# A change to a kernel

A Trainium2 kernel in raw Bass. Each change is traced through the code before it is run; then its result is given, and at the end why.

## The inputs

From the reference program:

~~~python
kernel_name = 'mk_perceiver_d1_seqx_r2_09b28c'
~~~

The reference program's inputs, by name, type and shape:

~~~text
x: float32 [8, 128, 512]
ctx_1024: float32 [8, 2048, 512]
L0_xattn_Wq: float32 [512, 512]
L0_xattn_Wk: float32 [512, 512]
L0_xattn_Wv: float32 [512, 512]
L0_xattn_Wo: float32 [512, 512]
L0_xattn_bo: float32 [512]
L0_attn_wq: float32 [512, 1024]
L0_attn_wk_down: float32 [512, 64]
L0_attn_wv_down: float32 [512, 64]
L0_attn_wk_up: float32 [32, 128]
L0_attn_wv_up: float32 [32, 128]
L0_attn_wo: float32 [1024, 512]
L0_ffn_Wg: float32 [512, 8]
L0_ffn_Wu: float32 [8, 512, 1024]
L0_ffn_Wd: float32 [8, 1024, 512]
L0_ffn_W1: float32 [512, 1024]
L0_ffn_W2: float32 [1024, 512]
~~~

## The kernel

This version passes the check below. Parts that the changes do not touch are left out, as marked.

~~~python
from contextlib import ExitStack
import concourse.bass as bass
from concourse import mybir
F32 = mybir.dt.float32
F32R = mybir.dt.float32r
U32 = mybir.dt.uint32
ALU = mybir.AluOpType
ACT = mybir.ActivationFunctionType
AX_X = mybir.AxisListType.X
P = 128
EPS = 1e-5
B, T, D = 8, 128, 512
# ... lines 13 to 16 left out
E, F = 8, 1024
MAX_TILES = B * T // P + (2 * B * T - E) // P + E
ROWS = MAX_TILES + 2
DC = D // P
# ... lines 21 to 26 left out
AHEAD = 1
CH = 8
def weight_chunk(up, down, i):
    if i < DC:
        return up[:, i, :]
    return down[:, 2 * (i - DC):2 * (i - DC) + 2, :].rearrange("p f n -> p (f n)")
def weight_source(up_ap, down_ap, i):
    if i < DC:
        return up_ap[i * P:(i + 1) * P, :]
    return down_ap[2 * (i - DC) * P:2 * (i - DC + 1) * P, :].rearrange("(f p) n -> p f n", p=P)
def raw_chunk(raw_u, raw_d, i):
    if i < DC:
        return raw_u[:, i, :]
    return raw_d[:, 2 * (i - DC):2 * (i - DC) + 2, :]
def cross_attention(nc, x_ap, ctx_ap, wq_ap, wk_ap, wv_ap, wxo_ap, q_dram, o_dram, rows_dram, wxo, wxo_in):
    with ExitStack() as ctx:
        def sb(name, shape, dt):
            return ctx.enter_context(nc.sbuf_tensor(name, shape, dt))
        def sem(name):
            return ctx.enter_context(nc.semaphore(name))
        wk = sb("wk", [P, 2, DC, D], F32R)
        wv = sb("wv", [P, 2, DC, D], F32R)
# ... lines 49 to 52 left out
        vt = sb("vt", [P, MT, D], F32)
        qa = sb("qa", [P, XH, T], F32R)
        qb = sb("qb", [P, XH, T], F32R)
# ... lines 56 to 59 left out
        one = sb("one", [P, 1], F32)
# ... lines 61 to 69 left out
        x_all = probs[:, :, :].rearrange("p a (b d) -> p (a b) d", d=D)
# ... lines 71 to 73 left out
        zero = pT_flat[:, 1, M - D:M]
# ... lines 75 to 104 left out
        raw_in = [sem("raw_in0"), sem("raw_in1")]
        hi_done = sem("hi_done")
# ... lines 107 to 127 left out
        HT = HB * T
# ... lines 129 to 133 left out
        def _(sp):
            def load_ctx(b, k, slot):
                sp.dma_start(stage[:, slot], ctx_ap[bass.ds(b, 1), k // 2, :, 2 * (k % 2):2 * (k % 2) + 2, :]
                             .rearrange("o p c m -> (o p) c m")).then_inc(raw_in[slot], 16)
            def load_weight(raw, ap, i, count):
                sp.dma_start(raw[:, 2 * i:2 * i + 2, :], ap[2 * i * P:(2 * i + 2) * P, :].rearrange("(c p) n -> p c n", p=P)) \
# ... lines 140 to 145 left out
            sp.dma_start(x_all[:, 0:HB], x_ap[0:HB].rearrange("b t d -> t b d")).then_inc(x_in[0], 16)
            for k in range(2, 4):
                sp.wait_ge(first_split, k - 1)
                load_ctx(0, k, k % 2)
            sp.dma_start(wq, wq_ap.rearrange("(c p) n -> p c n", p=P)).then_inc(wq_in, 16)
            sp.dma_start(x_all[:, HB:B], x_ap[HB:B].rearrange("b t d -> t b d")).then_inc(x_in[1], 16)
            for k in range(4, LB):
                sp.wait_ge(split_done, k - 1)
                load_ctx(0, k, k % 2)
            sp.wait_ge(zero_ok, 1)
            for n in range(B * T // P, ROWS):
                sp.dma_start(rows_dram[n], zero).then_inc(zeroed, 16)
            sp.dma_start(wxo[:, :, :], wxo_ap.rearrange("(c p) n -> p c n", p=P)).then_inc(wxo_in, 16)
            with sp.Fori(1, B) as b:
                for k in range(LB):
                    sp.wait_ge(split_done, b * LB + (k - 1))
                    load_ctx(b, k, k % 2)
            sp.wait_ge(zeroed, 16 * (ROWS - B * T // P))
            sp.wait_ge(wxo_in, 16)
        @block.gpsimd
        def _(pool):
            for count in (s_done, exp_done, pT_even, pT_odd, r_copied, on_done, o_stored):
                pool.sem_inc(count, AHEAD)
            pool.sem_inc(split_done, 2)
            pool.memset(one[:, :], 1.0).then_inc(ident_ok, 1)
# ... lines 171 to 173 left out
            pool.affine_select(out=ident[:, :], in_=ident[:, :], compare_op=ALU.not_equal, fill=1.0, base=0,
                               pattern=[[-1, P]], channel_multiplier=1).then_inc(ident_ok, 1)
            pool.wait_ge(ident_ok, 4)
            def split(hi, lo, raw, done, before):
                nc.gpsimd.tensor_tensor(hi, raw, one[:, 0:1].unsqueeze(2).broadcast_to([P, 2, QT]),
                                        ALU.mult).then_inc(hi_done, 1)
                pool.wait_ge(hi_done, before + 1)
                nc.gpsimd.tensor_tensor(lo, raw, hi, ALU.subtract).then_inc(done, 1)
            def split_ctx(b, k):
# ... lines 183 to 185 left out
                pool.wait_ge(raw_in[k % 2], b * (16 * LB // 2) + 16 * (k // 2 + 1))
# ... lines 187 to 203 left out
            with pool.Fori(1, B) as b:
# ... lines 205 to 207 left out
        def _(pe):
# ... lines 209 to 241 left out
            def batch(b, opening):
                def scores(h):
                    for j in range(4):
                        if h == 0:
                            pe.wait_ge(k_lo, b * (NQ * PAIRS) + ((NQ - 1) * PAIRS + j + 1))
                        else:
                            pe.wait_ge(exp_done, AHEAD + b * (2 * XH) + (2 * (h - 1) + j // 2 + 1))
# ... lines 249 to 253 left out
                pe.wait_ge(exp_done, AHEAD + b * (2 * XH))
# ... lines 255 to 286 left out
                def transposes(h):
                    e = h % 2
                    for j in range(4):
                        if j % 2 == 0:
                            pe.wait_ge(exp_done, AHEAD + b * (2 * XH) + (2 * h + j // 2 + 1))
# ... lines 292 to 294 left out
                        elif n == 2:
                            pe.wait_ge(r_copied, b + AHEAD)
                        else:
                            h3, j3 = (n - 3) // 4, (n - 3) % 4
                            pe.wait_ge((pT_even, pT_odd)[h3 % 2], AHEAD + b * MT + (4 * (h3 // 2) + j3 + 1))
# ... lines 300 to 303 left out
                def values(p, part):
                    if p == 0 and part == 0:
                        pe.wait_ge(on_done, AHEAD + b)
                        pe.wait_ge(v_copied, (b + 1) * MT)
                    pe.wait_ge(pT_even, AHEAD + b * MT + (4 * p + 2 * (part + 1)))
                    pe.wait_ge(pT_odd, AHEAD + b * MT + (4 * p + 2 * (part + 1)))
# ... lines 310 to 335 left out
            with pe.Fori(1, B) as b:
                batch(b, False)
        @block.scalar
        def _(act):
            act.sem_inc(proj_done, 2 * GQ)
            for i in range(2):
# ... lines 342 to 344 left out
                act.wait_ge(raw_in[i], 16)
# ... lines 346 to 357 left out
            def load_queries(b):
                for w, dst in enumerate((qa, qb)):
                    d = dst[:, :, :].bitcast(F32).rearrange("p (h e) t -> p h e t", e=2)
                    for e in range(2):
                        for to in range(2):
                            act.dma_start(d[to * XD:(to + 1) * XD, :, e, :],
                                          q_dram[w, :, e * XD:(e + 1) * XD, bass.ds(b * T, T)]
                                          .rearrange("h p t -> p h t")).then_inc(q_in, 16)
            def batch(b, opening):
# ... lines 367 to 372 left out
                if not opening:
                    act.wait_ge(s_done, AHEAD + b * (2 * XH))
# ... lines 375 to 401 left out
                if opening:
                    act.wait_ge(zeroed, 16 * (ROWS - B * T // P))
# ... lines 404 to 409 left out
                act.wait_ge(on_done, AHEAD + b + 1)
                act.dma_start(o_dram[bass.ds(b, 1)].rearrange("o p h t -> (o p) h t"), on[:, :, :]) \
                    .then_inc(o_stored, 16)
            batch(0, True)
            with act.Fori(1, B) as b:
                batch(b, False)
            act.wait_ge(o_stored, AHEAD + 16 * B)
        @block.vector
        def _(dve):
# ... lines 419 to 426 left out
            def statistics(half):
# ... lines 428 to 436 left out
                nc.vector.tensor_scalar(rstd[:, half * HB:(half + 1) * HB], mv[:, half * HB:(half + 1) * HB, 1], EPS,
                                        None, ALU.add).then_inc(bn_done, 1)
            def normalise(half):
                dve.wait_ge(rstd_done, half + 1)
                for n in range(half * HB, (half + 1) * HB):
                    nc.vector.tensor_scalar(x_all[:, n, :], x_all[:, n, :], mv[:, n, 0:1], rstd[:, n:n + 1],
                                            ALU.subtract, ALU.mult).then_inc(xn_done, 1)
            def copy_xT(n):
# ... lines 445 to 448 left out
                nc.vector.tensor_copy(xnT[:, :, i * T:(i + 1) * T], spare[i % 2].rearrange("p (c t) -> p c t", c=DC)) \
# ... lines 450 to 455 left out
            def batch(b, opening):
# ... lines 457 to 481 left out
                def maxes(h):
                    for j in range(2):
                        dve.wait_ge(s_done, AHEAD + b * (2 * XH) + (2 * h + j + 1))
# ... lines 485 to 487 left out
                    nc.vector.tensor_scalar(nmax[:, h:h + 1], smax[:, h, 0:1], smax[:, h, 1:2], -X_SCALE,
                                            ALU.max, ALU.mult).then_inc(nmax_done, 1)
# ... lines 490 to 497 left out
                dve.wait_ge(exp_done, AHEAD + (b + 1) * (2 * XH))
                nc.vector.tensor_tensor(rtot[:, :], rsum[:, :, 0], rsum[:, :, 1], ALU.add).then_inc(sum_done, 1)
# ... lines 500 to 502 left out
                dve.wait_ge(o_stored, AHEAD + b * 16)
# ... lines 504 to 507 left out
                dve.wait_ge(r_copied, b + (AHEAD + 1))
                nc.vector.tensor_tensor(on[:, :, :], ps_o[:, :, :], on[:, :, :], ALU.mult).then_inc(on_done, 1)
            batch(0, True)
            with dve.Fori(1, B) as b:
                batch(b, False)
def self_attention(nc, x_ap, bo_ap, wxo, wxo_in, wq_ap, wkd_ap, wvd_ap, wku_ap, wvu_ap, wo_ap, wg_ap, up_ap, down_ap,
                   o_dram, rows_dram, x2, xn3, logits, raw_u, raw_d, hu, hd, raw_in, hi_done, one):
    with ExitStack() as ctx:
        def sb(name, shape, dt=F32):
            return ctx.enter_context(nc.sbuf_tensor(name, shape, dt))
        def sem(name):
            return ctx.enter_context(nc.semaphore(name))
# ... lines 520 to 522 left out
        wo = sb("wo2", [P, SH, D])
# ... lines 524 to 528 left out
        wqlT = sb("wqlT", [P, SKV, D])
        wql = sb("wql", [P, DC, SKV, RL])
        wol = sb("wol", [P, SKV, D])
        wg = sb("wg", [P, DC, E])
        bo = sb("bo", [P, D])
# ... lines 534 to 538 left out
        hold = sb("hold", [P, 1])
        o_in = sb("o_in", [P, B, PAIRS, P])
        xnT = sb("xnT", [P, B, DC, T])
        qlT = sb("qlT", [P, SKV, B * T])
        vl = sb("vl", [P, B, SKV * LAT])
        sm = sb("sm", [P, 2, SKV, REP, T])
        pT = sb("pT2", [P, SKV, REP, T])
        uT = sb("uT", [P, SKV, T])
# ... lines 547 to 554 left out
        wqT = qlT[:, :, :].rearrange("p g (a n) -> p (g a) n", n=D)
# ... lines 556 to 614 left out
        def copy(ins, name):
            ins.then_inc(copied[PLACE[name][0]], 1)
# ... lines 617 to 622 left out
        consts = sem("consts")
# ... lines 624 to 640 left out
        def _(sp):
            sp.dma_start(bo[:, :], bo_ap.rearrange("(a n) -> a n", a=1).broadcast_to([P, D])).then_inc(bo_in, 16)
            for i, ap in enumerate((wku_ap, wvu_ap)):
                sp.dma_start(wup[:, i, :], ap).then_inc(wup_in, 16)
            sp.wait_ge(x_got[1], 16)
            sp.dma_start(wq[:, :, :], wq_ap.rearrange("(c p) n -> p c n", p=P)).then_inc(wq_in, 16)
            for w, ap in ((wkd, wkd_ap), (wvd, wvd_ap)):
                sp.dma_start(w[:, :, :], ap.rearrange("(c p) n -> p c n", p=P)).then_inc(wkv_in, 16)
            sp.dma_start(wo[:, :, :], wo_ap.rearrange("(c p) n -> p c n", p=P)).then_inc(wo_in, 16)
            sp.dma_start(wg[:, :, :], wg_ap.rearrange("(c p) n -> p c n", p=P)).then_inc(wg_in, 16)
            for i in range(CH):
                sp.dma_start(raw_chunk(raw_u, raw_d, i), weight_source(up_ap[0], down_ap[0], i)) \
                    .then_inc(raw_in[i], 16)
            sp.wait_ge(xn_done, 2 * B)
            sp.dma_start(rows_dram[0:B].rearrange("s t d -> t s d"), xn3[:, :, :]).then_inc(xn3_stored, 16)
            sp.wait_ge(xn3_stored, 16)
            for i in range(CH):
                sp.wait_ge(raw_in[i], 16)
        @block.gpsimd
        def _(pool):
            pool.memset(mhalf[:, :], -0.5).then_inc(consts, 1)
            pool.memset(ident[:, :], 0.0).then_inc(consts, 1)
            pool.memset(mask[:, :], 0.0).then_inc(consts, 1)
            pool.memset(one[:, :], 1.0).then_inc(one_set, 1)
            pool.wait_ge(consts, 3)
            pool.affine_select(out=ident[:, :], in_=ident[:, :], compare_op=ALU.not_equal, fill=1.0, base=0,
                               pattern=[[-1, P]], channel_multiplier=1).then_inc(consts, 1)
            pool.affine_select(out=mask[:, :], in_=mask[:, :], compare_op=ALU.is_ge, fill=-(2.0 ** 100), base=0,
                               pattern=[[-1, P]], channel_multiplier=1).then_inc(consts, 1)
            pool.wait_ge(bo_in, 16)
            for s in range(B):
                pool.wait_ge(x_got[s // HB], 16)
                nc.gpsimd.tensor_tensor(x2[:, s, :], x2[:, s, :], bo[:, :], ALU.add).then_inc(xb_done, 1)
# ... lines 674 to 678 left out
            for s in range(B):
# ... lines 680 to 683 left out
                pool.wait_ge(raw_in[s], 16)
                nc.gpsimd.tensor_tensor(weight_chunk(hu, hd, s), weight_chunk(raw_u, raw_d, s),
                                        one[:, 0:1].broadcast_to([P, F]), ALU.mult).then_inc(hi_done, 1)
        @block.tensor
        def _(pe):
# ... lines 689 to 696 left out
            def cross_out(s):
# ... lines 698 to 700 left out
                fill(accumulate(bank(name), [(o_in[:, s, p, :], wxo[:, p, :]) for p in range(PAIRS)]), name)
            def turn_norm(name, s, wait):
                await_empty(pe, name)
                pe.wait_ge(xn_done, wait)
                transpose_all(name, [xn3[:, s, c * P:(c + 1) * P] for c in range(DC)])
# ... lines 706 to 756 left out
            def scores(s):
                half = s // HB
                for g in range(SKV):
# ... lines 760 to 765 left out
                    fill(nc.tensor.matmul(bank(name), qlT[:, g, s * T:(s + 1) * T], kl[:, s % HB, g, :],
                                          start=False, stop=True), name)
            def attend(s):
# ... lines 769 to 774 left out
                for g in range(SKV):
                    await_copied(pe, f"pT{s}{g}")
                    for r in range(REP):
                        mm = nc.tensor.matmul(bank(f"u{s}")[r * LAT:(r + 1) * LAT, g * T:(g + 1) * T],
# ... lines 779 to 785 left out
            def gate(s):
                await_empty(pe, f"lg{s}")
                await_copied(pe, f"x3T{s}")
                fill(accumulate(bank(f"lg{s}")[:, 0:E], [(x3T[:, s % 2, c, :], wg[:, c, :]) for c in range(DC)]),
# ... lines 790 to 793 left out
            pe.wait_ge(consts, 5)
# ... lines 795 to 847 left out
        def _(act):
# ... lines 849 to 858 left out
            def spread_keys(half, g):
                name = f"kl{half}{g}"
                await_filled(act, name)
                for r in range(REP):
                    rows = slice(r * LAT, (r + 1) * LAT)
                    ins = nc.scalar.activation(kl[rows, :, g, r * T:(r + 1) * T],
                                               bank(name)[rows, :].rearrange("p (s t) -> p s t", s=HB), ACT.Copy)
                copy(ins, name)
            def exps(s):
                par = s % 2
                for g in range(SKV):
                    act.wait_ge(nmx_done, s * SKV + (g + 1))
                    for r in range(REP):
                        ins = nc.scalar.activation(sm[:, par, g, r, :], bank(f"sc{s}{g}")[:, r * T:(r + 1) * T],
                                                   ACT.Exp, bias=nmx[:, par, g, r:r + 1], scale=S_SCALE,
                                                   accum_out=sums[:, par, g, r:r + 1])
                    copy(ins, f"sc{s}{g}")
            for n, (a, b) in enumerate(((0, 1), (1, HB), (HB, B))):
                act.dma_start(o_in[:, a:b], o_dram[a:b].rearrange("s p h t -> p s h t")).then_inc(o_got[n], 16)
                if n < 2:
                    seqs = slice(n * HB, (n + 1) * HB)
                    act.dma_start(x2[:, seqs, :], x_ap[seqs].rearrange("s t d -> t s d")).then_inc(x_got[n], 16)
            act.wait_ge(consts, 5)
# ... lines 882 to 906 left out
            for g in range(SKV):
                take(f"ql0{g}", qlT[:, g, 0:HB * T])
            exps(0)
            exps(1)
            for s in range(B):
# ... lines 912 to 914 left out
                if s == 2:
                    for g in range(SKV):
                        take(f"ql1{g}", qlT[:, g, HB * T:B * T])
# ... lines 918 to 927 left out
        def _(dve):
            steps = [0]
            def link(ins):
                steps[0] += 1
                ins.then_inc(dve_step, 1)
                dve.wait_ge(dve_step, steps[0])
# ... lines 934 to 943 left out
            def add(name, s):
                par = s % 2
                await_filled(dve, name)
                copy(nc.vector.tensor_tensor(x2[:, s, :], bank(name), x2[:, s, :], ALU.add), name)
                await_copied(dve, name)
                nc.vector.memset(hold[:, :], 0.0)
                link(nc.vector.bn_stats(stats[:, par, :], x2[:, s, :]))
                nc.vector.memset(hold[:, :], 0.0)
                link(nc.vector.bn_aggr(mv[:, par, :], stats[:, par, :]))
                nc.vector.tensor_scalar(rstd[:, par, :], mv[:, par, 1:2], EPS, None, ALU.add).then_inc(var_done, 1)
            def norm(s, n):
                par = s % 2
                dve.wait_ge(rstd_done, n + 1)
                nc.vector.tensor_scalar(xn3[:, s, :], x2[:, s, :], mv[:, par, 0:1], rstd[:, par, :], ALU.subtract,
                                        ALU.mult).then_inc(xn_done, 1)
            def maxes(s):
                par = s % 2
                for g in range(SKV):
                    await_filled(dve, f"sc{s}{g}")
                    link(nc.vector.tensor_reduce(mx[:, par, g, :], bank(f"sc{s}{g}")
                                                 .rearrange("p (r t) -> p r t", r=REP), AX_X, ALU.max))
                    nc.vector.tensor_scalar(nmx[:, par, g, :], mx[:, par, g, :], -S_SCALE, None, ALU.mult) \
                        .then_inc(nmx_done, 1)
            def normalise(s):
                par = s % 2
                for g in range(SKV):
                    await_copied(dve, f"sc{s}{g}")
                    link(nc.vector.reciprocal(inv[:, par, g, :], sums[:, par, g, :]))
                    t = sm[:, par, g]
                    nc.vector.tensor_tensor(t, t, inv[:, par, g, :].unsqueeze(2).broadcast_to([P, REP, T]),
                                            ALU.mult).then_inc(p_done, 1)
            for s in range(B):
                dve.wait_ge(xb_done, s + 1)
                add(f"out{s}", s)
                if s:
                    norm(s - 1, s - 1)
            norm(B - 1, B - 1)
            maxes(0)
            maxes(1)
            normalise(0)
            for s in range(B):
                take(f"pT{s}1", pT[:, 1])
                take(f"u{s}", uT[:, :, :])
                if s + 1 < B:
                    normalise(s + 1)
                add(f"wo{s}", s)
                if s == 2:
                    norm(s, B + s)
                if s + 2 < B:
                    maxes(s + 2)
                if s != 2:
                    norm(s, B + s)
                if s >= HB:
                    await_filled(dve, f"lg{s - HB}")
                    copy(nc.vector.tensor_copy(logits[:, s - HB, :], bank(f"lg{s - HB}")[:, 0:E]), f"lg{s - HB}")
# ... lines 999 to 1005 stand in the diff
        def sem(name):
            return ctx.enter_context(nc.semaphore(name))
        FC = F // P
        NT = B * T // P
        NH = F // 512
        hu = [hu0, sb("hu1", [P, DC, F], F32R)]
        hd = [hd0, sb("hd1", [P, FC, D], F32R)]
        lu = [sb(f"lu{i}", [P, DC, F], F32R) for i in range(2)]
        ld = [sb(f"ld{i}", [P, FC, D], F32R) for i in range(2)]
        ident = sb("ident3", [P, P])
        before = sb("before", [P, P])
        ones = sb("ones3", [P, P])
        row, y, g = room[:, 0, :], room[:, 1, :], room[:, 2:4, :]
        rowT_h = sb("rowT_h", [P, DC, P], F32R)
# ... lines 1020 to 1027 stand in the diff
        lmax = sb("lmax", [P, NT])
        den = sb("den", [P, NT])
        rden = sb("rden3", [P, NT])
        top = sb("top", [P, NT, 8])
        index = sb("index", [P, NT, 8], U32)
        index_f = sb("index_f", [P, NT, 2])
        weight = sb("weight", [P, NT, 2])
        hit = sb("hit", [P, 2, NT, E])
        both = sb("both", [P, NT, E])
        rank = sb("rank", [P, NT, E])
        earlier = sb("earlier", [P, NT + 1, E])
        full = sb("full", [P, E, NT - 1])
        n_tiles = sb("n_tiles", [P, E])
        first = sb("first", [P, E + 1])
        first_i = sb("first_i", [P, E + 1], U32)
        slot = sb("slot", [P, 2, NT])
        slot_i = sb("slot_i", [P, 2, NT], U32)
        up_ps = ctx.enter_context(nc.psum_tensor("up_ps", [P, NH, 512], F32))
        gT_ps = ctx.enter_context(nc.psum_tensor("gT_ps", [P, NH, 4, P], F32))
        down_ps = ctx.enter_context(nc.psum_tensor("down_ps", [P, D], F32))
        rowT_ps = ctx.enter_context(nc.psum_tensor("rowT_ps", [P, DC, P], F32))
        rank_ps = ctx.enter_context(nc.psum_tensor("rank_ps", [P, NT, E], F32, ))
        total_ps = ctx.enter_context(nc.psum_tensor("total_ps", [P, 512], F32))
        consts = sem("consts3")
        route = sem("route")
        e_done = sem("e_done")
        hits_done = sem("hits_done")
        counted = sem("counted")
        slots_done = sem("slots_done")
        firsts_done = sem("firsts_done")
        rows_sent = sem("rows_sent")
        row_in = sem("row_in")
        rowT_done = sem("rowT_done")
        rowTh_done = sem("rowTh_done")
        rowTl_done = sem("rowTl_done")
        up_done = sem("up_done")
        gelu_done = sem("gelu_done")
        gT_done = sem("gT_done")
        gTh_done = sem("gTh_done")
        gTl_done = sem("gTl_done")
# ... lines 1068 to 1076 stand in the diff
            lo = eng.value_load(first_i[0:1, bass.ds(e, 1)], min_val=NT, max_val=MAX_TILES)
            hi = eng.value_load(first_i[0:1, bass.ds(e + 1, 1)], min_val=NT + 1, max_val=MAX_TILES)
            return lo, hi
        @block.sync
        def _(sp):
            def load_raw(s):
                for i in range(CH):
# ... lines 1084 to 1116 stand in the diff
                    pool.indirect_dma_start(
# ... lines 1118 to 1137 stand in the diff
                pe.wait_ge(row_in, n * 16 + 16)
                pe.wait_ge(rowTh_done, n + AHEAD)
                pe.wait_ge(rowTl_done, n + AHEAD)
                for c in range(DC):
                    mm = nc.tensor.transpose(rowT_ps[:, c, :], row[:, c * P:(c + 1) * P], ident[:, :])
                mm.then_inc(rowT_done, 1)
            def turn_hidden(t, n):
                pe.wait_ge(gelu_done, t * 2 + (n + 1))
                pe.wait_ge(gTl_done, t * 2 + (n + 2 * AHEAD - 1))
                for i in range(4):
                    mm = nc.tensor.transpose(gT_ps[:, n, i, :], g[:, n, i * P:(i + 1) * P], ident[:, :])
                mm.then_inc(gT_done, 1)
            def tile(t, par, chunks):
                wu, wd, ru, rd = hu[par], hd[par], lu[par], ld[par]
                pe.wait_ge(hi_done, chunks + DC)
                for n in range(NH):
                    cols = slice(n * 512, (n + 1) * 512)
                    if n == 0:
                        pe.wait_ge(rowTh_done, t + (AHEAD + 1))
                    for c in range(DC):
                        nc.tensor.matmul(up_ps[:, n, :], rowT_h[:, c, :], wu[:, c, cols], start=(c == 0), stop=False)
                    if n == 0:
                        pe.wait_ge(rowTl_done, t + (AHEAD + 1))
                    for c in range(DC):
                        nc.tensor.matmul(up_ps[:, n, :], rowT_l[:, c, :], wu[:, c, cols], start=False, stop=False)
                for n in range(NH):
                    cols = slice(n * 512, (n + 1) * 512)
                    for c in range(DC):
                        if n == 0:
                            pe.wait_ge(lo_done, chunks + (c + 1))
                        mm = nc.tensor.matmul(up_ps[:, n, :], rowT_h[:, c, :], ru[:, c, cols], start=False,
                                              stop=(c == DC - 1))
                    mm.then_inc(up_done, 1)
                turn_hidden(t, 0)
                turn(t + 1)
                turn_hidden(t, 1)
                pe.wait_ge(hi_done, chunks + CH)
                pe.wait_ge(y_copied, t + AHEAD)
                for f in range(FC):
                    if f % 4 == 0:
                        pe.wait_ge(gTh_done, t * 2 + (f // 4 + 1))
                    nc.tensor.matmul(down_ps[:, :], gT_h[:, f, :], wd[:, f, :], start=(f == 0), stop=False)
                for f in range(FC):
                    if f % 4 == 0:
                        pe.wait_ge(gTl_done, t * 2 + (f // 4 + 2 * AHEAD + 1))
                    nc.tensor.matmul(down_ps[:, :], gT_l[:, f, :], wd[:, f, :], start=False, stop=False)
                for f in range(FC):
                    if f % 2 == 0:
# ... lines 1186 to 1192 stand in the diff
            pe.wait_ge(hits_done, 1)
            nc.tensor.matmul(rank_ps[:, :, :], before[:, :], both[:, :, :], start=True, stop=True)
            nc.tensor.matmul(total_ps[:, 0:NT * E], ones[:, :], both[:, :, :], start=True, stop=True) \
                .then_inc(counted, 1)
            with pe.Fori(2, NT) as t:
                tile(t, 0, 0)
            pe.wait_ge(firsts_done, 1)
            with pe.Fori(0, E // 2) as j:
                for k in range(2):
                    with pe.Fori(*bounds(pe, j * 2 + k)) as t:
                        tile(t, 1 - k, j * (2 * CH) + CH * (k + 1))
        @block.scalar
        def _(act):
            def load_row(n):
                act.dma_start(row[:, :], rows_dram[bass.ds(n, 1)].rearrange("o p d -> (o p) d")).then_inc(row_in, 16)
# ... lines 1208 to 1216 stand in the diff
                    if i == DC and first is not None:
                        act.wait_ge(down_done, first)
                    nc.scalar.activation(weight_chunk(hu[s % 2], hd[s % 2], i), weight_chunk(raw_u, raw_d, i), ACT.Copy) \
                        .then_inc(hi_done, 1)
            def tile(t, before_load=None):
                for n in range(NH):
                    act.wait_ge(up_done, t * 2 + (n + 1))
                    nc.scalar.activation(g[:, n, :], up_ps[:, n, :], ACT.Gelu).then_inc(gelu_done, 1)
                for n in range(NH):
                    act.wait_ge(gT_done, t * 2 + (n + 1))
                    nc.scalar.activation(gT_h[:, 4 * n:4 * n + 4, :], gT_ps[:, n], ACT.Copy).then_inc(gTh_done, 1)
                round_row(t + 1)
                if before_load:
                    before_load()
                load_row(t + 2)
            act.sem_inc(rowTh_done, AHEAD)
            act.dma_start(row[:, :], rows_dram[0]).then_inc(row_in, 16)
            round_row(0)
            load_row(1)
            act.wait_ge(route, 2)
            nc.scalar.activation(probs[:, :, :], probs[:, :, :], ACT.Exp).then_inc(e_done, 1)
            for t in range(2):
                tile(t)
            round_weights(1, None)
            with act.Fori(2, NT - 2) as t:
                tile(t)
            tile(NT - 2, lambda: act.wait_ge(rows_sent, 16 * 2 * NT))
            tile(NT - 1)
            act.wait_ge(firsts_done, 1)
            for e in range(E):
# ... lines 1247 to 1255 stand in the diff
            def link(ins):
                steps[0] += 1
                ins.then_inc(route, 1)
                dve.wait_ge(route, steps[0])
            def row_rest(n):
                dve.wait_ge(rowTh_done, n + (AHEAD + 1))
                nc.vector.tensor_tensor(rowT_l[:, :, :], rowT_ps[:, :, :], rowT_h[:, :, :], ALU.subtract) \
                    .then_inc(rowTl_done, 1)
            def hidden_rest(t):
                for n in range(NH):
                    dve.wait_ge(gTh_done, t * 2 + (n + 1))
                    nc.vector.tensor_tensor(gT_l[:, 4 * n:4 * n + 4, :], gT_ps[:, n], gT_h[:, 4 * n:4 * n + 4, :],
                                            ALU.subtract).then_inc(gTl_done, 1)
            def add_shared(t):
                dve.wait_ge(down_done, t + 1)
                x2t = x2[:, bass.ds(t, 1), :].rearrange("p o d -> p (o d)")
                nc.vector.tensor_tensor(x2t, down_ps[:, :], x2t, ALU.add).then_inc(y_copied, 1)
            def spread(ap):
                return ap.unsqueeze(2).broadcast_to([P, NT, E])
            dve.sem_inc(rowTl_done, AHEAD)
            dve.sem_inc(gTl_done, 2 * AHEAD)
            dve.sem_inc(y_copied, AHEAD)
# ... lines 1278 to 1284 stand in the diff
                                        weight_chunk(hu[0], hd[0], i), ALU.subtract).then_inc(lo_done, 1)
            hidden_rest(0)
            row_rest(1)
            add_shared(0)
            dve.wait_ge(e_done, 1)
            link(nc.vector.tensor_reduce(den[:, :], probs[:, :, :], AX_X, ALU.add))
            link(nc.vector.reciprocal(rden[:, :], den[:, :]))
            link(nc.vector.tensor_tensor(probs[:, :, :], probs[:, :, :], spread(rden[:, :]), ALU.mult))
            for t in range(NT):
                last = nc.vector.max(top[:, t, :], probs[:, t, :])
            link(last)
            for t in range(NT):
# ... lines 1297 to 1303 stand in the diff
            nc.vector.tensor_tensor(both[:, :, :], hit[:, 0], hit[:, 1], ALU.add).then_inc(hits_done, 1)
            link(nc.vector.tensor_tensor(den[:, :], top[:, :, 0], top[:, :, 1], ALU.add))
# ... lines 1306 to 1311 stand in the diff
            row_rest(2)
            add_shared(1)
            dve.wait_ge(counted, 1)
            for t in range(NT):
                link(nc.vector.tensor_tensor(earlier[:, t + 1, :], total_ps[:, t * E:(t + 1) * E], earlier[:, t, :],
                                             ALU.add))
            link(nc.vector.tensor_tensor(full[:, :, :], earlier[:, NT, :].unsqueeze(2).broadcast_to([P, E, NT - 1]),
                                         thr[:, :].unsqueeze(1).broadcast_to([P, E, NT - 1]), ALU.is_gt))
            link(nc.vector.tensor_reduce(n_tiles[:, :], full[:, :, :], AX_X, ALU.add))
            for e in range(E):
                link(nc.vector.tensor_scalar(first[:, e + 1:e + 2], n_tiles[:, e:e + 1], first[:, e:e + 1], 1.0,
                                             ALU.add, ALU.add))
            nc.vector.tensor_copy(first_i[:, :], first[:, :]).then_inc(firsts_done, 1)
            link(nc.vector.tensor_tensor(rank[:, :, :], rank_ps[:, :, :], earlier[:, 0:NT, :], ALU.add))
            link(nc.vector.scalar_tensor_tensor(out=rank[:, :, :], in0=first[:, 0:E].unsqueeze(1)
                                                .broadcast_to([P, NT, E]), scalar=float(P), in1=rank[:, :, :],
                                                op0=ALU.mult, op1=ALU.add))
            for k in range(2):
                link(nc.vector.tensor_tensor(hit[:, k], hit[:, k], rank[:, :, :], ALU.mult))
                link(nc.vector.tensor_reduce(slot[:, k, :], hit[:, k], AX_X, ALU.add))
            nc.vector.tensor_copy(slot_i[:, :, :], slot[:, :, :]).then_inc(slots_done, 1)
            with dve.Fori(2, NT) as t:
                hidden_rest(t)
                row_rest(t + 1)
                add_shared(t)
            dve.wait_ge(firsts_done, 1)
            with dve.Fori(0, E) as e:
                with dve.Fori(*bounds(dve, e)) as t:
# ... lines 1340 to 1357 stand in the diff
        wxo_in = ctx.enter_context(nc.semaphore("wxo_in"))
        cross_attention(nc, x, ctx_t, xq, xk, xv, xo, q_dram, o_dram, rows_dram, wxo, wxo_in)
        x2 = ctx.enter_context(nc.sbuf_tensor("x2", [P, B, D], F32))
        xn3 = ctx.enter_context(nc.sbuf_tensor("xn3", [P, B, D], F32))
        logits = ctx.enter_context(nc.sbuf_tensor("logits", [P, B, E], F32))
        raw_u = ctx.enter_context(nc.sbuf_tensor("raw_u", [P, DC, F], F32))
        raw_d = ctx.enter_context(nc.sbuf_tensor("raw_d", [P, F // P, D], F32))
        hu = ctx.enter_context(nc.sbuf_tensor("hu0", [P, DC, F], F32R))
        hd = ctx.enter_context(nc.sbuf_tensor("hd0", [P, F // P, D], F32R))
        one = ctx.enter_context(nc.sbuf_tensor("one2", [P, 1], F32))
        raw_in = [ctx.enter_context(nc.semaphore(f"raw_in_w{i}")) for i in range(CH)]
# ... lines 1369 to 1375 stand in the diff
    from concourse import mybir as _mybir
    from concourse.bass_utils import run_bass_kernel_spmd as _run
    a = {k: _np.asarray(v) for k, v in inputs.items()}
    ctx_t = a["ctx_1024"].reshape(B, NQ, QT, DC, P).transpose(0, 1, 4, 3, 2)
    laid = [
        ("x", a["x"]), ("ctx", ctx_t), ("xq", a["L0_xattn_Wq"]), ("xk", a["L0_xattn_Wk"]),
        ("xv", a["L0_xattn_Wv"]), ("xo", a["L0_xattn_Wo"]), ("xbo", a["L0_xattn_bo"]),
        ("sq", a["L0_attn_wq"]), ("skd", a["L0_attn_wk_down"]), ("svd", a["L0_attn_wv_down"]),
        ("sku", a["L0_attn_wk_up"]), ("svu", a["L0_attn_wv_up"]), ("so", a["L0_attn_wo"]),
        ("gate", a["L0_ffn_Wg"]),
        ("up", _np.concatenate([a["L0_ffn_W1"][None], a["L0_ffn_Wu"]])),
        ("down", _np.concatenate([a["L0_ffn_W2"][None], a["L0_ffn_Wd"]])),
    ]
    nc = _bacc.Bacc("TRN2", target_bir_lowering=False, num_devices=1, dynamic_dma_scratch_size=4096)
    arrays, args = {}, []
    for name, v in laid:
        v = _np.ascontiguousarray(v)
        arrays[f"in_{name}_dram"] = v
        args.append(nc.dram_tensor(f"in_{name}_dram", v.shape, _mybir.dt.from_np(v.dtype), kind="ExternalInput").ap())
    args.append(nc.dram_tensor("out_0_dram", (B, T, D), _mybir.dt.float32, kind="ExternalOutput").ap())
# ... lines 1396 to 1398 left out
~~~

## The check

Each version is built for the chip and then run in the instruction-level simulator with its race detector on. The run must end, and the outputs must be finite and agree with the reference within bounds. A version can fail by a data race, a semaphore race, a deadlock, NaN or inf, wrong values, a read of memory that it has not written, or a refusal by the build. The simulator fills memory that was never written with NaN and refuses most reads of bytes that still belong to an earlier tile. The race detector takes semaphore waits and drains, with what follows from them, as order. Queue order serves between TensorE's matmuls and transposes, except in the row-tile case below; on another engine it does not order a compute instruction's write after an earlier compute instruction's read, whatever the distance. It also counts as data races, when nothing orders them, two engines on one PSUM bank and 32-partition quadrant, reads included; two matmuls from different row tiles of one tiling mode into one bank and quadrant; and two Pool instructions in which different Q7 cores both read or both write the same 16 partitions, the cores being counted from each operand's start partition. A wait on an engine's compute instruction covers its earlier compute instructions. Most reads of SBUF or PSUM bytes last written under another tensor's name are refused, padding included.

## Change 1, to the kernel above

~~~diff
--- before.py
+++ after.py
@@ -999,7 +999,7 @@
             for s in range(4, B):
                 await_filled(dve, f"lg{s}")
                 copy(nc.vector.tensor_copy(logits[:, s, :], bank(f"lg{s}")[:, 0:E]), f"lg{s}")
-def experts(nc, room, up_ap, down_ap, out_ap, rows_dram, x2, xn3, logits, raw_u, raw_d, hu0, hd0, raw_in, hi_done, one):
+def experts(nc, room, up_ap, down_ap, out_ap, rows_dram, meta_dram, x2, xn3, logits, raw_u, raw_d, hu0, hd0, raw_in, hi_done, one):
     with ExitStack() as ctx:
         def sb(name, shape, dt=F32):
             return ctx.enter_context(nc.sbuf_tensor(name, shape, dt))
@@ -1020,8 +1020,12 @@
         rowT_l = sb("rowT_l", [P, DC, P], F32R)
         gT_h = sb("gT_h", [P, FC, P], F32R)
         gT_l = sb("gT_l", [P, FC, P], F32R)
-        picked = [xn3, raw_u[:, :, :].rearrange("p c (h d) -> p (c h) d", d=D)]
+        token = sb("token", [P, NT])
+        tags = sb("tags", [P, 2, NT, 2])
+        pad = sb("pad", [P, MAX_TILES, 2])
         hold = sb("hold3", [P, 1])
+        target = sb("target", [P, 1], U32)
+        tag = sb("tag", [P, MAX_TILES + 1, 2])
         iota = sb("iota", [P, E])
         thr = sb("thr", [P, NT - 1])
         probs = sb("probs3", [P, NT, E])
@@ -1068,9 +1072,10 @@
         down_done = sem("down_done")
         lo_done = sem("lo_done")
         y_copied = sem("y_copied")
-        y_stored = sem("y_stored")
-        got = [sem(f"got{t}") for t in range(NT)]
-        mixed = sem("mixed")
+        tags_set = sem("tags_set")
+        padded = sem("padded")
+        tags_in = sem("tags_in")
+        added = sem("added")
         out_stored = sem("out_stored")
         block = ctx.enter_context(nc.Block())
         def bounds(eng, e):
@@ -1084,33 +1089,53 @@
                     sp.wait_ge(lo_done, CH * (s - 1) + i + 1)
                     sp.dma_start(raw_chunk(raw_u, raw_d, i), weight_source(up_ap[s], down_ap[s], i)) \
                         .then_inc(raw_in[i], 16)
-            for s in range(1, E + 1):
+            def store_out(t):
+                sp.wait_ge(y_copied, t + (AHEAD + 1))
+                sp.dma_start(out_ap[t], x2[:, t, :]).then_inc(out_stored, 16)
+            sp.wait_ge(tags_set, 1)
+            sp.dma_start(meta_dram.rearrange("(p r) w -> p r w", p=P), pad[:, :, :]).then_inc(padded, 16)
+            load_raw(1)
+            for t in range(NT - 2):
+                store_out(t)
+            load_raw(2)
+            for t in range(NT - 2, NT):
+                store_out(t)
+            sp.wait_ge(added, 16 * 2 * NT)
+            sp.dma_start(tag[:, 0:MAX_TILES, :], meta_dram.rearrange("(r p) w -> p r w", p=P)).then_inc(tags_in, 16)
+            for s in range(3, E + 1):
                 load_raw(s)
-            for t in range(NT):
-                sp.wait_ge(mixed, 2 * (t + 1))
-                sp.dma_start(out_ap[t], x2[:, t, :]).then_inc(out_stored, 16)
             sp.wait_ge(out_stored, 16 * NT)
         @block.gpsimd
         def _(pool):
-            pool.sem_inc(y_stored, 16 * (NT - 1))
             pool.memset(ident[:, :], 0.0).then_inc(consts, 1)
             pool.memset(before[:, :], 0.0).then_inc(consts, 1)
             pool.memset(ones[:, :], 1.0).then_inc(consts, 1)
             pool.memset(hold[:, :], 0.0).then_inc(consts, 1)
+            pool.iota(token[:, :], pattern=[[P, NT]], base=0, channel_multiplier=1,
+                      allow_small_or_imprecise_dtypes=True).then_inc(consts, 1)
             pool.iota(iota[:, :], pattern=[[1, E]], base=0, channel_multiplier=0,
                       allow_small_or_imprecise_dtypes=True).then_inc(consts, 1)
             pool.iota(thr[:, :], pattern=[[P, NT - 1]], base=P, channel_multiplier=0,
                       allow_small_or_imprecise_dtypes=True).then_inc(consts, 1)
-            pool.wait_ge(consts, 6)
+            pool.wait_ge(consts, 7)
             pool.affine_select(out=ident[:, :], in_=ident[:, :], compare_op=ALU.not_equal, fill=1.0, base=0,
                                pattern=[[-1, P]], channel_multiplier=1).then_inc(consts, 1)
             pool.affine_select(out=before[:, :], in_=before[:, :], compare_op=ALU.is_ge, fill=1.0, base=0,
                                pattern=[[-1, P]], channel_multiplier=1).then_inc(consts, 1)
-            def weights_rest(s):
-                for i in range(CH):
+            def weights_rest(s, chunks):
+                for i in chunks:
                     pool.wait_ge(hi_done, s * CH + (i + 1))
                     nc.gpsimd.tensor_tensor(weight_chunk(lu[s % 2], ld[s % 2], i), weight_chunk(raw_u, raw_d, i),
                                             weight_chunk(hu[s % 2], hd[s % 2], i), ALU.subtract).then_inc(lo_done, 1)
+            def add_rows(t):
+                pool.wait_ge(y_copied, t + (AHEAD + 1))
+                nc.gpsimd.tensor_tensor(hold[:, :], hold[:, :], hold[:, :], ALU.add)
+                pool.indirect_dma_start(
+                    out=out_ap.rearrange("b t d -> (b t) d"),
+                    out_offset=bass.IndirectOffsetOnAxis(
+                        ap=target[:, :], axis=0),
+                    in_=y[:, :], in_offset=None, bounds_check=B * T - 1, oob_is_err=False,
+                    compute_op=ALU.add).then_inc(added, 16)
             pool.wait_ge(slots_done, 1)
             for t in range(NT):
                 for k in range(2):
@@ -1118,20 +1143,31 @@
                         out=rows_dram.rearrange("n p d -> (n p) d"),
                         out_offset=bass.IndirectOffsetOnAxis(ap=slot_i[:, k, t:t + 1], axis=0),
                         in_=xn3[:, t, :], in_offset=None).then_inc(rows_sent, 16)
-            for s in range(1, E + 1):
-                weights_rest(s)
-            pool.wait_ge(lo_done, CH * (E + 1))
-            pool.wait_ge(rows_sent, 16 * 2 * NT)
-            end = pool.value_load(first_i[0:1, E:E + 1], min_val=NT, max_val=MAX_TILES)
-            pool.wait_ge(row_in, end * 16 + 32)
-            pool.wait_ge(y_stored, end * 16)
-            nc.gpsimd.tensor_tensor(hold[:, :], hold[:, :], hold[:, :], ALU.add)
+            weights_rest(1, range(CH))
+            pool.wait_ge(tags_set, 2)
+            pool.wait_ge(padded, 16)
             for t in range(NT):
                 for k in range(2):
                     pool.indirect_dma_start(
-                        out=picked[k][:, t, :], out_offset=None,
-                        in_=rows_dram.rearrange("n p d -> (n p) d"),
-                        in_offset=bass.IndirectOffsetOnAxis(ap=slot_i[:, k, t:t + 1], axis=0)).then_inc(got[t], 16)
+                        out=meta_dram, out_offset=bass.IndirectOffsetOnAxis(ap=slot_i[:, k, t:t + 1], axis=0),
+                        in_=tags[:, k, t, :], in_offset=None).then_inc(added, 16)
+            pool.wait_ge(firsts_done, 1)
+            pool.wait_ge(tags_in, 16)
+            pool.wait_ge(out_stored, 16 * NT)
+            for e in range(E):
+                lo, hi = bounds(pool, e)
+                if e + 2 <= E:
+                    weights_rest(e + 2, range(DC))
+                add_rows(lo)
+                if e + 2 <= E:
+                    weights_rest(e + 2, range(DC, CH))
+                with pool.Fori(lo + 1, hi) as t:
+                    add_rows(t)
+            end = pool.value_load(first_i[0:1, E:E + 1], min_val=NT, max_val=MAX_TILES)
+            pool.wait_ge(row_in, end * 16 + 32)
+            pool.wait_ge(rows_sent, 16 * 2 * NT)
+            pool.wait_ge(added, end * 16 + NT * 16)
+            nc.gpsimd.tensor_tensor(hold[:, :], hold[:, :], hold[:, :], ALU.add)
         @block.tensor
         def _(pe):
             def turn(n):
@@ -1186,7 +1222,7 @@
                         pe.wait_ge(lo_done, chunks + (DC + f // 2 + 1))
                     mm = nc.tensor.matmul(down_ps[:, :], gT_h[:, f, :], rd[:, f, :], start=False, stop=(f == FC - 1))
                 mm.then_inc(down_done, 1)
-            pe.wait_ge(consts, 8)
+            pe.wait_ge(consts, 9)
             turn(0)
             tile(0, 0, 0)
             tile(1, 0, 0)
@@ -1208,9 +1244,6 @@
             def round_row(n):
                 act.wait_ge(rowT_done, n + 1)
                 nc.scalar.activation(rowT_h[:, :, :], rowT_ps[:, :, :], ACT.Copy).then_inc(rowTh_done, 1)
-            def store(t):
-                act.wait_ge(y_copied, t + (AHEAD + 1))
-                act.dma_start(rows_dram[bass.ds(t, 1)].rearrange("o p d -> (o p) d"), y[:, :]).then_inc(y_stored, 16)
             def round_weights(s, first):
                 for i in range(CH):
                     act.wait_ge(raw_in[i], 16 * (s + 1))
@@ -1247,9 +1280,7 @@
                 if e + 2 <= E:
                     round_weights(e + 2, act.value_load(first_i[0:1, e:e + 1], min_val=NT, max_val=MAX_TILES))
                 with act.Fori(*bounds(act, e)) as t:
-                    store(t - 1)
                     tile(t)
-            store(act.value_load(first_i[0:1, E:E + 1], min_val=NT, max_val=MAX_TILES) - 1)
         @block.vector
         def _(dve):
             steps = [0]
@@ -1278,7 +1309,8 @@
             row_rest(0)
             link(nc.vector.tensor_reduce(lmax[:, :], logits[:, :, :], AX_X, ALU.max))
             link(nc.vector.tensor_tensor(probs[:, :, :], logits[:, :, :], spread(lmax[:, :]), ALU.subtract))
-            nc.vector.memset(y[:, :], 0.0)
+            nc.vector.memset(pad[:, :, 1:2], 0.0)
+            nc.vector.memset(pad[:, :, 0:1].bitcast(U32), B * T).then_inc(tags_set, 1)
             for i in range(CH):
                 dve.wait_ge(hi_done, i + 1)
                 nc.vector.tensor_tensor(weight_chunk(lu[0], ld[0], i), weight_chunk(raw_u, raw_d, i),
@@ -1297,7 +1329,7 @@
                 last = nc.vector.max_index(index[:, t, :], top[:, t, :], probs[:, t, :])
             link(last)
             link(nc.vector.tensor_copy(index_f[:, :, :], index[:, :, 0:2]))
-            dve.wait_ge(consts, 8)
+            dve.wait_ge(consts, 9)
             for k in range(2):
                 link(nc.vector.tensor_tensor(hit[:, k], iota[:, :].unsqueeze(1).broadcast_to([P, NT, E]),
                                              index_f[:, :, k:k + 1].broadcast_to([P, NT, E]), ALU.is_equal))
@@ -1306,6 +1338,10 @@
             link(nc.vector.reciprocal(rden[:, :], den[:, :]))
             link(nc.vector.tensor_tensor(weight[:, :, :], top[:, :, 0:2], rden[:, :].unsqueeze(2)
                                          .broadcast_to([P, NT, 2]), ALU.mult))
+            for k in range(2):
+                link(nc.vector.tensor_copy(tags[:, k, :, 0].bitcast(U32), token[:, :]))
+                ins = nc.vector.tensor_copy(tags[:, k, :, 1], weight[:, :, k])
+            ins.then_inc(tags_set, 1)
             link(nc.vector.memset(earlier[:, 0, :], 0.0))
             link(nc.vector.memset(first[:, 0:1], float(NT)))
             hidden_rest(1)
@@ -1340,18 +1376,15 @@
                     hidden_rest(t)
                     row_rest(t + 1)
                     dve.wait_ge(down_done, t + 1)
-                    dve.wait_ge(y_stored, t * 16)
-                    nc.vector.tensor_copy(y[:, :], down_ps[:, :]).then_inc(y_copied, 1)
-            for t in range(NT):
-                dve.wait_ge(got[t], 32)
-                for k in range(2):
-                    nc.vector.scalar_tensor_tensor(out=x2[:, t, :], in0=picked[k][:, t, :], scalar=weight[:, t, k:k + 1],
-                                                   in1=x2[:, t, :], op0=ALU.mult, op1=ALU.add).then_inc(mixed, 1)
-                    if k == 0:
-                        dve.wait_ge(mixed, 2 * t + 1)
+                    dve.wait_ge(added, t * 16 + NT * 16)
+                    dve.wait_ge(tags_in, 16)
+                    nc.vector.tensor_copy(target[:, :], tag[:, bass.ds(t, 1), 0:1].rearrange("p o w -> p (o w)").bitcast(U32))
+                    nc.vector.tensor_scalar(y[:, :], down_ps[:, :], tag[:, bass.ds(t, 1), 1:2].rearrange("p o w -> p (o w)"),
+                                            None, ALU.mult).then_inc(y_copied, 1)
 def perceiver_block(nc, x, ctx_t, xq, xk, xv, xo, xbo, sq, skd, svd, sku, svu, so, gate, up, down, out):
     q_dram = nc.dram_tensor("q_scratch", (2, PAIRS, P, B * T), F32, kind="Internal").ap()
     o_dram = nc.dram_tensor("o_scratch", (B, P, PAIRS, T), F32, kind="Internal").ap()
+    meta_dram = nc.dram_tensor("meta_scratch", (MAX_TILES * P, 2), F32, kind="Internal").ap()
     rows_dram = nc.dram_tensor("rows_scratch", (ROWS, P, D), F32, kind="Internal").ap()
     with ExitStack() as ctx:
         wxo = ctx.enter_context(nc.sbuf_tensor("wxo", [P, PAIRS, D], F32))
@@ -1369,7 +1402,7 @@
         hi_done = ctx.enter_context(nc.semaphore("hi_done_w"))
         self_attention(nc, x, xbo, wxo, wxo_in, sq, skd, svd, sku, svu, so, gate, up, down, o_dram, rows_dram,
                        x2, xn3, logits, raw_u, raw_d, hu, hd, raw_in, hi_done, one)
-        experts(nc, wxo, up, down, out, rows_dram, x2, xn3, logits, raw_u, raw_d, hu, hd, raw_in, hi_done, one)
+        experts(nc, wxo, up, down, out, rows_dram, meta_dram, x2, xn3, logits, raw_u, raw_d, hu, hd, raw_in, hi_done, one)
 def kernel(**inputs):
     import numpy as _np
     import concourse.bacc as _bacc
~~~

### Trace

1. The diff, hunk by hunk.
 - `experts` gains `meta_dram`.
 - `picked` goes; `token`, `tags`, `pad`, `target`, `tag` arrive in SBUF.
 - `y_stored`, `got`, `mixed` go; `tags_set`, `padded`, `tags_in`, `added` arrive.
 - SP: padding store, interleaved `load_raw`/`store_out`, tag load.
 - Pool: a `token` iota, consts 6→7, `weights_rest` by chunk range, `add_rows`, a tag scatter, an expert loop with accumulating scatters into `out_ap`.
 - PE and DVE: consts 8→9. ACT: `store` removed.
 - DVE: `y` memset replaced by two `pad` memsets; tag building; the final mixing replaced by `target` and a weighted `y`.
 - `meta_scratch` of (MAX_TILES*P, 2) in DRAM.

2. Space. MAX_TILES = 8 + 2040//128 + 8 = 31. Large tensors per partition: wxo 8192, x2 and xn3 32768, raw 32768, hu0/hd0 32768, hu1/hd1 32768, lu/ld 65536, rowT 4096, gT 8192, three squares 1536, logits 256: 218880 bytes. PAIRS is taken as 4, since `room[:, 2:4]` holds F = 1024. The small ones add about 2830, giving about 221710. New: 32 + 128 + 248 + 4 + 256 = 668, so about 222380. The limit is about 229376 − 4096 (the scratch argument), or about 225,100. About 2,700 bytes remain; padding each small tensor to 32 bytes costs only a few hundred. It fits, if nothing else is reserved.

3. Constants. Pool memsets give 4, iotas 3: `consts` = 7, then two affine_selects give 9. PE and DVE wait for 9. `token` = 128·t + p, and `x2[:, t, :]` holds token p of sequence t, so that is the flat row of `out_ap`.

4. Metadata. DVE writes column 1 of `pad` as 0.0, then column 0 as uint32 1024 with `.then_inc(tags_set, 1)`; that wait covers the earlier memset. SP waits for 1 and stores all 3968 rows (`(p r)`, 31 per partition). Pool waits `tags_set` 2 and `padded` 16 before scattering. `token` is read after consts 9; `weight` comes from a linked instruction. The second k's increment covers all four tag copies. Slots start at first = 8, row 1024, and end below 3968. Different (token, k) pairs have distinct slots, so the 16 scatters touch disjoint rows. SP waits `added` 256 and loads with `(r p)`, so `tag[p, r]` is row r·128 + p, matching row tiles. All of `tag[:, 0:31]` is written, and t is at most 30.

5. Numeric values. `tags[:, k, :, 0].bitcast(U32)` from fp32 `token` converts; values below 1024 are exact. U32→U32 into `target` keeps 1024 exactly. DMA moves the bits raw. Padding rows get index 1024 against `bounds_check=B * T - 1` = 1023 with `oob_is_err=False`, hence skipped. Could one scatter name a token twice? The Trainium skill's DMA page says repeated destinations lose addends. One tile serves one expert, and a token's two choices are different experts, so indices in it are unique.

6. Counting `added`. After tags: 16·16 = 256. DVE waits `t * 16 + NT * 16`: t=8 gives 256; t=9 gives 272, the add of tile 8; last t=end−1 gives 16·end+112, all but its own add. The final Pool wait is 16·end+128 = 256+16·(end−8). Can SP's 256 be met by an add? No: adds follow `tags_in`, which follows SP's wait. Each add is complete before the next is issued, since `y_copied` t+2 comes after DVE's wait for the previous one. This is what the skill's rule on accumulating DMAs requires, and it also frees `y` and `target`.

7. `y_copied`. It starts at 1, and shared tile t makes it t+2. `store_out(t)` waits t+2. Expert tile 8 makes 10, and `add_rows(8)` waits 10. The copy to `target` precedes the `y` instruction on DVE and is covered by its increment. Pool also waits `out_stored` 128 before the first add, so the base stores into `out_ap` are ordered. `x2` is not written after the shared tiles. `y` without its memset: its first reader is the add after tile 8's write.

8. Deadlock among SP, Pool and ACT. `load_raw(1)` needs lo_done 1..8 from DVE. ACT rounds weights 1 after tiles 0 and 1; Pool's `weights_rest(1)` reaches 16. Stores 0..5 need only shared tiles with s=0 weights. `load_raw(2)` needs 9..16. ACT's `tile(NT - 2)` waits `rows_sent`, issued before `weights_rest(1)`. Stores 6, 7 finish, tags follow, then `load_raw(3)`.

9. e=0: ACT rounds weights 2 from already loaded raws, waiting down_done 8, without needing Pool. Pool does chunks 0..3, then `add_rows(8)`, needing tile 8: weights 1, lo_done 16, all present. Then chunks 4..7 give lo_done 24 and release `load_raw(3)`. Tile 9 on DVE waits for add 8, which Pool issues without any later tile. e=1: ACT rounds weights 3 once raws arrive; its wait down_done ≥ first[1] needs the last tile of e=0, which needs `y_copied` one tile behind, served. PE for expert 1 needs lo_done up to 24, set in e=0. A middle case e=4 rounds 6 with expert weights 5 in use, same pattern. e=7 has no rest and only adds. No cycle.

10. Buffers under `weights_rest`. Writing `lu[0]` for s=2 while PE reads shared lows? Pool's hi_done follows ACT having seen the last shared `up_done`, and the `ld` part follows `down_done`. Delaying Pool only makes it later. `raw` is reloaded after `lo_done` of each chunk.

11. `hold`. Each `add_rows` has a read and write of `hold` with no increment of its own. Does the next trip order after it? The DMA issued behind it on Pool raises `added`, DVE waits, then raises `y_copied`, then Pool waits. The stated rule that a wait on an engine's instruction covers earlier ones closes this if the Pool-issued DMA counts as Pool's instruction; that is the least certain link. The first trip is after consts 7.

12. Loops and operands. Every expert has at least one tile (first adds 1), so `add_rows(lo)` is always due. `Fori(lo + 1, hi)` may have no trips when an expert has at most 128 tokens; a mean of 256 makes that unlikely, and whether it skips is builder behaviour. `tensor_scalar` has one PSUM tensor and a [P, 1] fp32 SBUF scalar, legal. The accumulating scatter is on GpSimd, as the skill requires. `bass.ds(t, 1)` with t up to 31 fits 32 slots of `tag`.

13. Removals. ACT's `store` went together with DVE's `y_stored` wait and Pool's preset and final wait. Row loads number end+2, matching `end * 16 + 32`.

14. Weighing. No certain fault appeared. The riskiest access is the accumulating scatter of `y` through `target` into `out_ap`; `dve.wait_ge(added, t * 16 + NT * 16)` with `pool.wait_ge(out_stored, 16 * NT)` closes it. Residual doubts are the `hold` chain, a register-indexed scalar operand and a zero-trip loop. The forecast is a pass.

Verdict before the run: it passes the check (chance of passing: 80 in 100).

### Result

The version failed with a data race.

~~~text
RaceCondition: Single-core race (core 0)
READ(hold3) without proper synchronization with prior op WRITE(hold3) which is Pool instruction #233, but this READ is only synchronized with Pool instructions through #212.
Prior Instruction I-4766 :  PL TensorTensor wait:S[y_copied]>=R[Pool_tmp_4763] out=[dt.float32@hold3_set:[[1, 128], [1, 1]]] in=[dt.float32@hold3_set:[[1, 128], [1, 1]], dt.float32@hold3_set:[[1, 128], [1, 1]]] op=AluOpType.add 
Current Instruction I-4788 :  PL TensorTensor wait:S[y_copied]>=R[Pool_tmp_4785] out=[dt.float32@hold3_set:[[1, 128], [1, 1]]] in=[dt.float32@hold3_set:[[1, 128], [1, 1]], dt.float32@hold3_set:[[1, 128], [1, 1]]] op=AluOpType.add 
~~~

## Trying a fix

The READ of `hold3` in I-4788 lacks order after the WRITE of `hold3` by I-4766, Pool instruction #233; I-4788 is synchronized only through #212. Both are the `hold` add in `add_rows`, which the change repeats per tile with no increment. Step 11 leaned on a chain: the scatter raises `added`, DVE waits for it and raises `y_copied`, Pool waits for that. But the scatter's increment reports DMA data landed, so the chain orders the transfers and says nothing of the Pool add in front. The last `hold` add, after `end` is loaded, has the same slip. A repair must count each add's own completion before the next one. `consts` stands at 9 when `add_rows(8)` begins, so one increment per add makes it t + 2 after tile t, and no new semaphore or preset is needed.

~~~diff
--- before.py
+++ after.py
@@ -1130,5 +1130,6 @@
             def add_rows(t):
                 pool.wait_ge(y_copied, t + (AHEAD + 1))
-                nc.gpsimd.tensor_tensor(hold[:, :], hold[:, :], hold[:, :], ALU.add)
+                pool.wait_ge(consts, t + 1)
+                nc.gpsimd.tensor_tensor(hold[:, :], hold[:, :], hold[:, :], ALU.add).then_inc(consts, 1)
                 pool.indirect_dma_start(
                     out=out_ap.rearrange("b t d -> (b t) d"),
@@ -1168,4 +1169,5 @@
             pool.wait_ge(rows_sent, 16 * 2 * NT)
             pool.wait_ge(added, end * 16 + NT * 16)
+            pool.wait_ge(consts, end + 1)
             nc.gpsimd.tensor_tensor(hold[:, :], hold[:, :], hold[:, :], ALU.add)
         @block.tensor
~~~

Tile 8 waits for `consts` 9, tile t for t + 1, and the last add for end + 1, which is 9 + (end - 8), so each read of `hold` follows the previous write's completion. PE and DVE passed their waits for 9 before `y_copied` could reach 10, so the new increments come after those waits. No wait depends on a later increment, and no space is added. The main risk is another race in the expert loop, which this one hid. Chance of passing: 79 in 100.

The patched version passed the check.

The run confirms that counting each `hold` add on `consts` clears this race and that none shows behind it; the patched version was not run on a chip. The patch supplies the missing order and keeps the whole change; the values should be the same without it, since `hold` stays 0.0. Pool now issues each add only after the one before has completed. The try said that a repair must count each add's own completion. That is stricter than the rule: a wait that reaches a later Pool compute instruction with an increment would also cover the add. The wait on `consts` for `end + 1` mends the last add; no run tested either hunk alone.

## Why change 1 failed

The deciding rule is that a read on Pool, with no explicit drain between, needs a wait that reaches the completion of the writer, or of a later compute instruction on the writer's engine, even when that engine is Pool too.

Before the change one TensorTensor on `hold` ran, and its only earlier writer was the memset that `pool.wait_ge(consts, 6)` covered.

On a chip the old form should be harmless (not run): `hold` is 0.0, 0.0 + 0.0 stays 0.0, nothing else printed reads it, and each core touches the same partitions every time.

The trace in hindsight. Step 11 went wrong. It asked the right question of `hold`, then closed it with the rule that a wait on an engine's compute instruction covers its earlier compute instructions, "if the Pool-issued DMA counts as Pool's instruction". It does not. An explicit drain, or a Pool compute instruction with an increment that a wait of Pool reaches, the add itself or a later one such as those of `weights_rest` on `lo_done`, could cover it, and the failing version has neither between one trip of the `Fori` loop and the next. The doubt was named here and again in step 14, yet the forecast stayed a pass.

The comparison with the old kernel, where this TensorTensor stood once and outside any loop, was never made.

Step 12 lets t reach 31 in `bass.ds(t, 1)`, against 30 in step 4; 30 is right, and harmless here. The zero-trip doubt in step 12 names lines that the patched version keeps.

To carry over. When a compute instruction with no increment is moved into a repeated body ahead of a DMA, check whether its next trip reads or rewrites what it wrote; the DMA's semaphore orders the transfer, not the engine instruction issued before it.
